# A change to a kernel

A Trainium2 kernel in raw Bass. Each change is traced through the code before it is run; then its result is given, and at the end why.

## The inputs

The reference program's inputs, by name, type and shape:

~~~text
x: float32 [625, 768]
src: int32 [20625]
dst: int32 [20625]
L0_gnn_W: float32 [768, 768]
L0_gnn_b: float32 [768]
L0_mix_W_qkv: float32 [768, 2304]
L0_mix_W_proj: float32 [768, 768]
L0_mix_b_proj: float32 [768]
L0_mix_proj_mat: float32 [266, 64]
L0_ffn_gate_w: float32 [768, 16]
L0_ffn_gate_b: float32 [16]
L0_ffn_fc1_w: float32 [16, 768, 1536]
L0_ffn_fc1_b: float32 [16, 1536]
L0_ffn_ln_w: float32 [16, 1536]
L0_ffn_ln_b: float32 [16, 1536]
L0_ffn_fc2_w: float32 [16, 1536, 768]
L0_ffn_fc2_b: float32 [16, 768]
~~~

## The kernel

This version passes the check below. Parts that the changes do not touch are left out, as marked.

~~~python
import math
from contextlib import ExitStack
import concourse.bass as bass
from concourse import mybir
F32 = mybir.dt.float32
F32R = mybir.dt.float32r
BF16 = mybir.dt.bfloat16
F16 = mybir.dt.float16
I32 = mybir.dt.int32
U32 = mybir.dt.uint32
ALU = mybir.AluOpType
ACT = mybir.ActivationFunctionType
AX = mybir.AxisListType
N, D = 625, 768
TP, NT = 125, 5
C = D // 128
EDGES = 20625
ET = EDGES // TP
BUCKETS = NT * NT
# ... lines 20 to 28 left out
H, HD, M = 12, 64, 266
MAIN = 256
TAIL = M - MAIN
# ... lines 32 to 34 left out
E, F = 16, 1536
FC = F // 128
# ... lines 37 to 40 left out
BLOCKS = NT + (E - 1) + (N * TOPK - (E - 1)) // SLOTS
TW = BLOCKS + 2
ROUND = 12582912.0
EXPERT, LAST_OF, NEW_BEFORE = range(3)
# ... lines 45 to 55 left out
def beside(n, third):
    return ET_TILES * (3 * (n - FIRST_BESIDE) + third) // (3 * (LAST_BESIDE - FIRST_BESIDE))
class Chain:
    def __init__(self, eng, sem, base=0):
        self.eng, self.sem, self.base, self.n = eng, sem, base, 0
    def __call__(self, ins):
        ins.then_inc(self.sem, 1)
        self.n += 1
        self.eng.wait_ge(self.sem, self.base + self.n)
def row(v):
    return v.rearrange("(a n) -> a n", a=1)
def rsqrt(dve, link, y, v, eps, half, tmp):
# ... lines 68 to 70 left out
    for _ in range(3):
        if v.shape[-1] == 1:
            link(dve.scalar_tensor_tensor(out=tmp, in0=y, scalar=half, in1=y, op0=ALU.mult, op1=ALU.mult))
        else:
            link(dve.tensor_tensor(tmp, y, y, ALU.mult))
            link(dve.tensor_tensor(tmp, tmp, half, ALU.mult))
        link(dve.scalar_tensor_tensor(out=y, in0=tmp, scalar=1.5, in1=y, op0=ALU.subtract, op1=ALU.mult))
def gps_kernel(nc, x, src, dst, gnn_w, gnn_b, w_qkv, w_proj, b_proj, proj_mat, gate_w, gate_b,
               fc1_w, fc1_b, ln_w, ln_b, fc2_w, fc2_b, out, xn2_dram, table_dram,
               edge_dram, region_dram, bias1_dram, bias2_dram):
    ctx = ExitStack()
    with ctx:
        base0 = (nc.sbuf_base + 31) // 32 * 32
        def at(name, offset, shape, dt=F32):
            return nc.alloc_sbuf_tensor_at(name, shape, dt, offset=base0 + offset)
        KB6 = F * 4
        w1hi = at("w1hi", 0, [128, C, F], F32R)
        w1lo = at("w1lo", 6 * KB6, [128, C, F], F32R)
        w2hi = at("w2hi", 12 * KB6, [128, FC, D], F32R)
        w2lo = at("w2lo", 18 * KB6, [128, FC, D], F32R)
        w1raw = at("w1raw", 6 * KB6, [128, C, F])
        w2raw = at("w2raw", 18 * KB6, [128, FC, D])
        LOOP = 27 * KB6
        xg = at("xg", LOOP, [128, D])
        xthi = at("xthi", LOOP + 3072, [128, C, 128], F32R)
        xtlo = at("xtlo", LOOP + 6144, [128, C, 128], F32R)
        hid = at("hid", LOOP + 9216, [128, F])
        hthi = at("hthi", LOOP + 15360, [128, FC, 128], F32R)
        htlo = at("htlo", LOOP + 21504, [128, FC, 128], F32R)
        ysb = at("ysb", LOOP + 27648, [128, D])
        endhi = at("endhi", 0, [128, FC, 128], F32R)
        endlo = at("endlo", 6144, [128, FC, 128], F32R)
        SMALL = LOOP + 30720 + 3104
        wraw = {"k": at("wk", 0, [128, C, D]), "v": at("wv", 18432, [128, C, D]),
                "q": at("wq", 150016, [128, C, D]), "h": at("wg", 55296, [128, C, D])}
        wlow = {"k": at("wklo", 0, [128, C, D], F32R), "v": at("wvlo", 18432, [128, C, D], F32R),
                "q": at("wqlo", 150016, [128, C, D], F32R), "h": at("wglo", 55296, [128, C, D], F32R)}
# ... lines 108 to 120 left out
        xn = at("xn", 162560, [TP, NT, D])
        xhi = at("xhi", 88832, [128, C, N + 1], F32R)
        xlo = at("xlo", 73728, [128, C, N + 1], F32R)
        ao = at("ao", 88832, [TP, NT, D])
        hs = at("hs", 89088, [TP, NT, D])
        xn2 = at("xn2", 73728, [TP, NT, D])
# ... lines 127 to 132 left out
        hrow = at("hrow", 168448, [TP, NT, D])
        wp = at("wp", 150016, [128, C, D])
        xs = at("xs", 184320, [TP, NT, D])
# ... lines 136 to 142 left out
        bias2 = at("bias2", 28864, [TP, 2, D], F32)
        iota_n = at("iota_n", 183808, [128, TP], F16)
        sq = at("sq", 193536, [128, 2, N])
        ehot = at("ehot", 104192, [TP, BUCKETS, ET], BF16)
# ... lines 147 to 153 stand in the diff
            size = 2 if dt in (BF16, F16) else 4
            t = at(name, m0, shape, dt)
            m0 += (math.prod(shape[1:]) * size + 31) // 32 * 32
# ... lines 157 to 175 left out
        def rt(name, shape, dt=F32):
            nonlocal r0
            size = 4 if dt != BF16 else 2
            t = at(name, r0, shape, dt)
            r0 += (math.prod(shape[1:]) * size + 31) // 32 * 32
            return t
        cmp1 = rt("cmp1", [TP, NT, E, E], BF16)
        cmp2 = rt("cmp2", [TP, NT, E, E], BF16)
        bcmp = rt("bcmp", [128, TW, E])
        sc = rt("sc", [TP, NT, E])
        pr = rt("pr", [TP, NT, E])
        mx = rt("mx", [TP, NT])
        rank = rt("rank", [TP, NT, E])
        comb = rt("comb", [TP, NT, E])
        member = rt("member", [TP, NT, E], BF16)
        pos = rt("pos", [TP, NT, E])
        quo = rt("quo", [TP, NT, E])
        pick = rt("pick", [TP, 2, NT, E])
        slotf = rt("slotf", [TP, TOPK, NT])
        total = rt("total", [128, NT, E])
        nblk = rt("nblk", [128, E])
        base = rt("base", [128, E])
        btmp = rt("btmp", [128, E, E])
        biota_i = rt("biota_i", [128, TW], I32)
        biota = rt("biota", [128, TW])
        bsum = rt("bsum", [128, TW])
# ... lines 202 to 208 stand in the diff
        s0 = SMALL
        def small(name, shape, dt=F32):
            nonlocal s0
            size = 2 if dt in (BF16, F16) else 4
            t = at(name, s0, shape, dt)
            s0 += (math.prod(shape[1:]) * size + 31) // 32 * 32
            return t
        assert SMALL >= 184320 + NT * D * 4
        ident = small("ident", [128, 128])
        lnwb = small("lnwb", [128, 2, E, FC])
        lnw, lnb = lnwb[:, 0, :, :], lnwb[:, 1, :, :]
        src_i = at("src_i", s0, [TP, 2, ET], I32)
        ef = at("ef", s0 + 1344, [TP, 2, ET])
# ... lines 222 to 228 stand in the diff
        lnmv = at("lnmv", s0 + 1728, [TP, NT, 2])
        lnrs = at("lnrs", s0 + 1792, [TP, 5, NT])
        sel2 = at("sel2", s0 + 3488, [128, WIDE + 10])
        diag = at("diag", s0 + 2496, [TAILS, H])
        dinv = at("dinv", s0 + 2752, [TP, 5, NT])
        kmax = at("kmax", s0 + 2880, [128, 16])
        rden = at("rden", s0 + 2592, [TP, 2, 6])
        prefix = at("prefix", s0 + 2944, [TP, 128], BF16)
        onesb = at("onesb", s0 + 3200, [TP, 128], BF16)
        kmax5 = kmax[0:TP, 4:4 + 2 * NT]
        s0 += 4096
        table = small("table", [128, TW, 2], I32)
        shared = small("shared", [128, NT, 2], I32)
        sharedf = small("sharedf", [128, NT])
        pair = at("pair", s0, [TP, TOPK, NT, 2], I32)
        slot = at("slot", s0 + 160, [TP, TOPK, NT], U32)
        tri = at("tri", s0 + 256, [128, E, E], BF16)
        s0 += 768
        btab = small("btab", [128, 3, TW + 1], I32)
        st6 = small("st6", [128, 3, 6])
        mv = small("mv", [128, 2])
        rs = small("rs", [128, 4])
        gidx = small("gidx", [128, 1], U32)
        sidx = small("sidx", [128, 2], U32)
        xpad = small("xpad", [128, C])
        ones = small("ones", [128, WIDE])
        assert base0 + s0 <= nc.sbuf_usable_end, (base0 + s0, nc.sbuf_usable_end)
        banks = ctx.enter_context(nc.psum_tensor("banks", [128, 8 * 512], F32))
        bank = [banks[:, 512 * b:512 * b + 512] for b in range(8)]
        hid_ps = bank[0:3]
        tr_ps = bank[3:6]
        y_ps = bank[6:8]
# ... lines 261 to 310 left out
        groups([("at",) + k for k in T8], R8)
# ... lines 312 to 322 left out
        groups([("gate", 0)], [5])
# ... lines 324 to 329 left out
        groups([("gate", 1)], [7])
# ... lines 331 to 334 left out
        def fill(pe, key):
# ... lines 336 to 347 left out
        def sems(names):
            return [sem(n) for n in names.split()]
        ld_x = [sem(f"ld_x{i}") for i in range(NT)]
        ld_idx, ld_bias, ld_proj, ld_gate, ld_ln, ld_wp, ld_eb, ld_gb, ld_table, ld_edges, ld_offs, ld_bf = sems(
            "ld_idx ld_bias ld_proj ld_gate ld_ln ld_wp ld_eb ld_gb ld_table ld_edges ld_offs ld_bf")
        st_x1 = [sem(f"st_x1_{i}") for i in range(NT)]
        st_xn2 = [sem(f"st_xn2_{i}") for i in range(NT)]
        st_padrow, st_pad, st_slot, st_epad, st_offs, st_bias = sems(
# ... lines 356 to 368 stand in the diff
        ld_w1 = [sem(f"ld_w1_{u}") for u in range(C)]
        ld_w2 = [sem(f"ld_w2_{u}") for u in range(C)]
        w1_hi, w2_hi, w1_lo, w2_lo, w1_lo_pool, w2_lo_pool, w1_used, w2_used = sems(
            "w1_hi w2_hi w1_lo w2_lo w1_lo_pool w2_lo_pool w1_used w2_used")
        gidx_ok, gathered, x_turned, xthi_ok, xtlo_ok = sems("gidx_ok gathered x_turned xthi_ok xtlo_ok")
        fc1_ok, gelu_ok, ln_own, ln_ok, h_turned, v_scaled, hthi_ok, htlo_ok = sems(
            "fc1_ok gelu_ok ln_own ln_ok h_turned v_scaled hthi_ok htlo_ok")
        fc2_ok, y_ok, sidx_ok, scattered = sems("fc2_ok y_ok sidx_ok scattered")
# ... lines 377 to 382 left out
        def turn_tokens(pe, name, rows, ready):
            for kind, k in T8:
                ps = fill(pe, (name, kind, k))
                if kind == "c":
# ... lines 387 to 392 left out
                filled(last, (name, kind, k))
        def take_turned(act, name, to):
            for kind, k in T8:
                ps = read(act, (name, kind, k))
                if kind == "c":
# ... lines 398 to 402 left out
                emptied(ins, (name, kind, k))
        def all_turned(eng, name):
            for kind, k in T8:
                taken(eng, (name, kind, k))
# ... lines 407 to 414 left out
        def split_low(dve, name, s):
            dve.wait_ge(half_hi, HALVES.index((name, s)) + 1)
            dve.tensor_tensor(wlow[name][:, :, 384 * s:384 * s + 384], wraw[name][:, :, 384 * s:384 * s + 384],
                              high_half(name, s)[:, :, :].bitcast(F32), ALU.subtract).then_inc(half_lo, 1)
# ... lines 419 to 429 left out
        def split_lo(eng, second, e, units):
            mine = eng.engine == mybir.EngineType.Pool
            low = (w2_lo_pool if mine else w2_lo) if second else (w1_lo_pool if mine else w1_lo)
            for u in units:
                if pools(second, u) == mine:
                    eng.wait_ge(w2_hi if second else w1_hi, C * e + u + 1)
                    eng.tensor_tensor(unit(w2lo if second else w1lo, second, u), unit(w2raw if second else w1raw, second, u),
                                      unit(w2hi if second else w1hi, second, u).bitcast(F32), ALU.subtract).then_inc(low, 1)
# ... lines 438 to 444 left out
        def entry(eng, r, j, top):
            return eng.value_load(btab[0:1, r, bass.ds(j, 1)], min_val=0, max_val=top)
        def block_count(eng, r, less):
            return eng.value_load(btab[0:1, r, TW:TW + 1], min_val=NT + E - 1 - less, max_val=BLOCKS - less)
        def with_first(eng, j, do):
            with eng.If(entry(eng, LAST_OF, j, 1)):
                do(eng, False, entry(eng, EXPERT, j + 1, E - 1))
        def with_second(eng, j, do):
            with eng.If(entry(eng, NEW_BEFORE, j, 1)):
                do(eng, True, entry(eng, EXPERT, j - 1, E - 1))
# ... lines 455 to 460 left out
        def _(sp):
# ... lines 462 to 467 left out
            def load_qkv(name, a):
                sp.dma_start(wraw[name][:, :, :], w_qkv.rearrange("(c p) n -> p c n", c=C)[:, :, a:a + D]).then_inc(ld_w[name], 16)
            load_qkv("v", 2 * D)
            load_qkv("k", D)
            sp.wait_ge(epad_ok, 1)
            sp.dma_start(edge_dram.rearrange("(p w) a -> p w a", p=128), epad[:, :, :].bitcast(I32)).then_inc(st_epad, 16)
            sp.dma_start(bias_f[:, 0:F // 8], fc1_b.rearrange("e (j c) -> (e j) c", j=8)).then_inc(ld_bf, 16)
            sp.dma_start(bias_f[:, F // 8:], fc2_b.rearrange("e (j c) -> (e j) c", j=8)).then_inc(ld_bf, 16)
            done(sp, ("xt", "l", 4))
            sp.wait_ge(eslot_ok, 2)
            load_qkv("q", 0)
# ... lines 479 to 486 stand in the diff
                    sp.dma_start(xs[a:b, i, :], x[TP * i + a:TP * i + b, :]).then_inc(ld_x[i], 16)
            sp.dma_start(wp[:, :, :], w_proj.rearrange("(c p) n -> p c n", c=C)).then_inc(ld_wp, 16)
            fc1_units = fc1_w.rearrange("e (c p) n -> e p c n", c=C)
            fc2_units = fc2_w.rearrange("e (c p) n -> e p c n", c=FC)
            def load(second, e, u):
                if second:
                    sp.dma_start(w2raw[:, 2 * u:2 * u + 2, :], fc2_units[bass.ds(e, 1), :, 2 * u:2 * u + 2, :]
                                 .rearrange("a p c n -> (a p) c n")).then_inc(ld_w2[u], 16)
                else:
                    sp.dma_start(w1raw[:, u, :], fc1_units[bass.ds(e, 1), :, u, :]
# ... lines 497 to 500 left out
            sp.dma_start(bias2[:, 0, :], row(gnn_b).broadcast_to([TP, D])).then_inc(ld_bias, 16)
            sp.dma_start(bias2[:, 1, :], row(b_proj).broadcast_to([TP, D])).then_inc(ld_bias, 16)
# ... lines 503 to 505 left out
            for u in range(3):
                load(True, 0, u)
            sp.dma_start(xn2_dram[N:N + 1, :].rearrange("a (p c) -> (a p) c", p=128), xpad[:, :]).then_inc(st_padrow, 16)
# ... lines 509 to 518 stand in the diff
            sp.dma_start(gateb[:, :], row(gate_b).broadcast_to([TP, E])).then_inc(ld_gb, 16)
            sp.wait_ge(route_const, 2)
            sp.dma_start(table_dram.rearrange("(p w) a -> p w a", p=128), padt[:, :, :]).then_inc(st_pad, 16)
            for i in range(NT):
# ... lines 523 to 533 left out
            nb = sp.value_load(btab[0:1, LAST_OF, TW:TW + 1], min_val=NT + E - 1, max_val=BLOCKS)
            def load_first(j):
                with sp.If(entry(sp, LAST_OF, j, 1)):
                    e = entry(sp, EXPERT, j + 1, E - 1)
                    for u in range(C):
                        sp.wait_ge(w1_used, C * j + u + 1)
                        load(False, e, u)
            def load_second(j):
                with sp.If(entry(sp, NEW_BEFORE, j, 1)):
                    e = entry(sp, EXPERT, j - 1, E - 1)
                    for u in range(C):
                        sp.wait_ge(w2_used, C * j + u + 1)
                        load(True, e, u)
            with sp.Fori(FIXED, nb) as j:
                load_second(j)
                load_first(j)
            load_second(nb)
        @block.gpsimd
        def _(pool):
            pool.iota(iota_i[:, :], [[1, TP]], base=0, channel_multiplier=0)
            pool.iota(etile_i[:, :], [[1, 2]], base=0, channel_multiplier=2).then_inc(iota_ok, 1)
# ... lines 555 to 563 left out
            pool.memset(xlo[:, :, N:N + 1].bitcast(F32), 0.0).then_inc(const_ok, 1)
            pool.wait_ge(const_ok, 1)
            pool.affine_select(out=ident[:, :], in_=ident[:, :], compare_op=ALU.not_equal, fill=1.0, base=0,
                               pattern=[[-1, 128]], channel_multiplier=1)
            pool.affine_select(out=prefix[:, :], in_=prefix[:, :], compare_op=ALU.is_ge, fill=0.0, base=-1,
                               pattern=[[1, 128]], channel_multiplier=-1)
            pool.affine_select(out=tri[:, :, :], in_=tri[:, :, :], compare_op=ALU.is_ge, fill=0.0, base=-1,
                               pattern=[[1, E], [-1, E]], channel_multiplier=0)
            pool.affine_select(out=diag[:, :], in_=diag[:, :], compare_op=ALU.is_ge, fill=0.0, base=0,
                               pattern=[[-TAIL, H]], channel_multiplier=1)
            pool.memset(sel2[0:64, 10:11], 0.5).then_inc(const_ok, 1)
            pool.wait_ge(const_ok, 2)
            pool.memset(sel2[64:128, 11:12], 0.5).then_inc(const_ok, 1)
            pool.wait_ge(const_ok, 3)
            pool.affine_select(out=diag[:, :], in_=diag[:, :], compare_op=ALU.is_ge, fill=0.0, base=TAIL - 1,
                               pattern=[[TAIL, H]], channel_multiplier=-1).then_inc(const_ok, 1)
            pool.wait_ge(const_ok, 4)
            pool.wait_ge(st_epad, 16)
            for k in range(ET):
                for n, (a, b) in enumerate(HALVES_OF_EDGES):
                    if k == a:
                        pool.wait_ge(eslot_ok, n + 1)
                if k >= IN_FLIGHT:
                    pool.wait_ge(st_edges[k % IN_FLIGHT], 16 * (k // IN_FLIGHT))
                pool.indirect_dma_start(out=edge_dram, out_offset=bass.IndirectOffsetOnAxis(ap=eslot[:, k:k + 1], axis=0),
# ... lines 589 to 595 stand in the diff
            pool.tensor_copy(sharedf[:, :], shared[:, :, 0]).then_inc(shared_rows, 1)
            pool.wait_ge(shared_rows, 3)
            pool.affine_select(out=sharedf[:, :], in_=sharedf[:, :], compare_op=ALU.is_ge, fill=float(N), base=TP - 1,
                               pattern=[[0, NT]], channel_multiplier=-1).then_inc(shared_rows, 1)
            pool.wait_ge(shared_rows, 4)
            pool.tensor_copy(shared[:, :, 0], sharedf[:, :]).then_inc(shared_rows, 1)
            done(pool, ("pj", NT - 1, 1))
            pool.memset(gatew[:, C * E:], 0.0).then_inc(gate_pad, 1)
            pool.wait_ge(h_scaled, NT)
# ... lines 605 to 613 stand in the diff
            pool.iota(pair[:, :, :, 0], [[0, TOPK], [TP, NT]], base=0, channel_multiplier=1).then_inc(route_const, 2)
            pool.memset(xg[:, :], 0.0).then_inc(xt_zero, 1)
            pool.wait_ge(shared_rows, 5)
# ... lines 617 to 623 left out
            pool.sem_inc(gidx_ok, NT - 1)
            def gather(b):
                pool.tensor_copy(gidx[:, 0:1], table[:, bass.ds(b, 1), 0]).then_inc(gidx_ok, 1)
                pool.wait_ge(gidx_ok, b)
                pool.sem_inc(passed, 1)
                pool.indirect_dma_start(out=xg[:, :], out_offset=None, in_=xn2_dram,
                                        in_offset=bass.IndirectOffsetOnAxis(ap=gidx[:, 0:1], axis=0)).then_inc(gathered, 16)
# ... lines 631 to 633 left out
            def take_slots(j):
                pool.tensor_copy(sidx[:, :], table[:, bass.ds(j - 1, 1), :].rearrange("p w a -> p (w a)")).then_inc(sidx_ok, 1)
            def scatter(j):
                pool.wait_ge(sidx_ok, j)
                pool.wait_ge(y_ok, j + 1)
                pool.sem_inc(passed, 1)
                pool.indirect_dma_start(out=out, out_offset=bass.IndirectOffsetOnAxis(ap=sidx[:, 0:1], axis=0),
# ... lines 641 to 643 left out
            def low_beside_gelu(j):
                def do(eng, second, e):
                    eng.wait_ge(fc1_ok, 3 * j + 1)
# ... lines 647 to 662 left out
            for k in range(TOPK):
                for i in range(NT):
                    pool.indirect_dma_start(
                        out=table_dram, out_offset=bass.IndirectOffsetOnAxis(ap=slot[:, k, i:i + 1], axis=0),
# ... lines 667 to 673 left out
            gather_after(3)
            scatter(3)
            take_shared(4)
# ... lines 677 to 693 stand in the diff
            pool.wait_ge(gathered, 16 * end)
        @block.vector
        def _(dve):
            link = Chain(dve, dve_own)
            def norm(rows, to, p, own):
                width = rows.shape[-1]
                step = 512 if width % 512 == 0 else 384
                parts = width // step
# ... lines 702 to 704 left out
                dve.sem_inc(passed, 1)
                own(dve.bn_aggr(mv[0:p, :], st6[0:p, 0:parts, :]))
                rsqrt(dve, own, rs[0:p, 3:4], mv[0:p, 1:2], LN_EPS, rs[0:p, 1:2], rs[0:p, 2:3])
                return dve.tensor_scalar(to, rows, mv[0:p, 0:1], rs[0:p, 3:4], ALU.subtract, ALU.mult)
# ... lines 709 to 714 left out
            link(dve.tensor_scalar(eq[:, :, :], eq[:, :, :], ROUND, ROUND, ALU.add, ALU.subtract))
# ... lines 716 to 722 left out
            def run(a, b):
                hot = ehot[:, a:b, :].rearrange("p b k -> p (b k)")
                return dve.tensor_tensor_scan(erun[:, a:b, :].rearrange("p b k -> p (b k)"),
                                              ones[0:TP, 0:1].broadcast_to([TP, (b - a) * ET]), hot,
                                              0.0 if a == 0 else erun[:, a - 1, ET - 1:ET], ALU.mult, ALU.add)
            def bucket_totals():
                link(dve.tensor_copy(elast[:, :], erun[:, :, ET - 1]))
                dve.tensor_copy(etot[:, 0:1], elast[:, 0:1])
                dve.tensor_tensor(etot[:, 1:BUCKETS], elast[:, 1:BUCKETS], elast[:, 0:BUCKETS - 1], ALU.subtract).then_inc(etot_ok, 1)
            def edge_slots():
                ps = read(dve, ("er", 0))
                link(dve.tensor_scalar(etiles[:, :], ps[:, 32:32 + BUCKETS], 1.0 / 128, 127.0 / 128 - 0.5 + 0.5 / 128, ALU.mult, ALU.add))
                link(dve.tensor_scalar(etiles[:, :], etiles[:, :], ROUND, ROUND, ALU.add, ALU.subtract))
                link(dve.tensor_tensor_scan(eend[:, :], ones[:, 0:BUCKETS], etiles[:, :], 0.0, ALU.mult, ALU.add))
                link(dve.tensor_tensor(efrom[:, :], eend[:, :], etiles[:, :], ALU.subtract))
# ... lines 738 to 740 left out
                link(dve.tensor_tensor(efrom[0:TP, 1:BUCKETS], efrom[0:TP, 1:BUCKETS], elast[:, 0:BUCKETS - 1], ALU.subtract))
            def slots_of(a, b):
# ... lines 743 to 749 left out
                link(dve.tensor_scalar(base_of, base_of, ROUND, ROUND, ALU.add, ALU.subtract))
                link(dve.scalar_tensor_tensor(out=value, in0=base_of, scalar=-EDGE_RANGE, in1=value, op0=ALU.mult, op1=ALU.add))
                link(dve.tensor_scalar(quo_of, value, 1.0 / 128, -0.5 - 0.5 / 128, ALU.mult, ALU.add))
                link(dve.tensor_scalar(quo_of, quo_of, ROUND, ROUND, ALU.add, ALU.subtract))
# ... lines 754 to 757 left out
            def tile_regions():
                link(dve.tensor_tensor(etcmp[:, :, :], eend[:, :].unsqueeze(1).broadcast_to([128, 2, BUCKETS]),
                                       etile[:, :].unsqueeze(2).broadcast_to([128, 2, BUCKETS]), ALU.is_le))
# ... lines 761 to 764 left out
                link(dve.tensor_scalar(quarter, quarter, ROUND, ROUND, ALU.add, ALU.subtract))
                link(dve.tensor_scalar(quarter, quarter, 512.0 - 4 * TP, None, ALU.mult))
                link(dve.scalar_tensor_tensor(out=at_column, in0=region, scalar=float(TP), in1=quarter, op0=ALU.mult, op1=ALU.add))
                dve.tensor_copy(eoffs[:, :], at_column).then_inc(eoffs_ok, 1)
# ... lines 769 to 778 stand in the diff
                dve.tensor_tensor(oh[:, n % RING, :, :, :], iota_r[:, :, :].unsqueeze(1).broadcast_to([128, BATCH, TP, 2]),
                                  ecode[:, BATCH * n:BATCH * n + BATCH, :].unsqueeze(2).broadcast_to([128, BATCH, TP, 2]),
                                  ALU.is_equal).then_inc(oh_ready, 1)
# ... lines 782 to 786 left out
            def x_lower(kind, k):
                dve.wait_ge(xhi_ok, T8.index((kind, k)) + 1)
                ps = bank[plan[("xt", kind, k)][0]]
                if kind == "c":
                    ins = dve.tensor_tensor(xlo[:, k, 0:4 * TP], ps[:, 0:4 * TP], xhi[:, k, 0:4 * TP].bitcast(F32), ALU.subtract)
                else:
                    n = min(C, k + 4) - k
                    ins = dve.tensor_tensor(xlo[:, k:k + n, 4 * TP:N], ps[:, 0:n * TP].rearrange("p (c t) -> p c t", t=TP),
                                            xhi[:, k:k + n, 4 * TP:N].bitcast(F32), ALU.subtract)
                emptied(ins, ("xt", kind, k))
# ... lines 797 to 799 left out
            dve.sem_inc(passed, 1)
# ... lines 801 to 809 left out
            dve.wait_ge(const_ok, 1)
            link(run(0, 8))
            for kind, k in T8[:C]:
                x_lower(kind, k)
            split_low(dve, "h", 0)
            for kind, k in T8[C:]:
                x_lower(kind, k)
# ... lines 817 to 830 left out
            def square(name, o):
# ... lines 832 to 836 left out
                elif n >= 2:
                    dve.wait_ge(sq_used, n - 1 if n <= C else n - 2)
                of = kt if name == "k" else qt
                dve.tensor_tensor(sq[:, n % 2, :], of[:, o, :], of[:, o, :], ALU.mult).then_inc(sq_ok, 1)
# ... lines 841 to 858 left out
            dve.tensor_scalar(nbias[:, 2, :], nbias[:, 0, :], -1.0, kmax[0:TP, 1:2], ALU.mult, ALU.subtract).then_inc(kbias_ok, 1)
# ... lines 860 to 870 left out
            def q_bias(i, p):
# ... lines 872 to 876 left out
                dve.tensor_tensor(nbias[:, 3, n:n + 2], nbias[:, 3, n:n + 2], nbias[:, 1, n:n + 2],
                                  ALU.subtract).then_inc(qbias_ok, 1)
            def q_features(i, g):
# ... lines 880 to 884 left out
                dve.tensor_scalar(q1tail[:, i % 2, heads, :], q1[i % 2][:, heads, MAIN:M], FEAT_EPS, ratio,
                                  ALU.add, ALU.mult).then_inc(q1_ok, 1)
            squares_to(("sqq", 0), 1)
            taken(dve, ("sqq", 0))
            for g in range(2):
                ps = read(dve, ("kvt", g))
                dve.wait_ge(const_ok, 4)
# ... lines 892 to 917 left out
            dve.tensor_copy(iota_r[:, :, :], iota_n[:, :].unsqueeze(2).broadcast_to([128, TP, 2])).then_inc(iota_r_ok, 1)
# ... lines 919 to 952 left out
            for n in range(1, COUNT_BANKS, 2):
                width = min(4, BUCKETS - 4 * n) * TP
                dve.tensor_copy(adj[:, 4 * TP * n:4 * TP * n + width], bank[n][0:TP, 0:width]).then_inc(adj_ok, 1)
# ... lines 956 to 975 left out
            def x1_and_norm(i):
# ... lines 977 to 982 left out
                dve.sem_inc(x1_ok, 1)
                norm(xs[:, i, :], xn2[:, i, :], TP, link).then_inc(xn2_ok, 1)
            def x_low_shared():
                dve.wait_ge(xthi_ok, 1)
                dve.wait_ge(xt_zero, 1)
                dve.tensor_tensor(xtlo[:, :, 0:TP], xn2t[:, 0, :, :], xthi[:, :, 0:TP].bitcast(F32), ALU.subtract).then_inc(xtlo_ok, 1)
            def x_low(b):
# ... lines 990 to 992 left out
                dve.tensor_tensor(xtlo[:, 4:6, :].rearrange("p c t -> p (c t)"), tr_ps[1][:, 0:256],
                                  xthi[:, 4:6, :].rearrange("p c t -> p (c t)").bitcast(F32), ALU.subtract).then_inc(xtlo_ok, 1)
            STEPS = 11
            def hidden_low(j, hi=hthi, lo=htlo):
                dve.wait_ge(hthi_ok, j)
                dve.tensor_tensor(lo[:, :, :].rearrange("p c t -> p (c t)"), hid[:, :],
                                  hi[:, :, :].rearrange("p c t -> p (c t)").bitcast(F32), ALU.subtract).then_inc(htlo_ok, 1)
# ... lines 1000 to 1007 left out
            def scores():
# ... lines 1009 to 1012 left out
                dve.tensor_tensor(sc[:, :, :], sc[:, :, :], mx[:, :].unsqueeze(2).broadcast_to([TP, NT, E]),
                                  ALU.subtract).then_inc(sc_ok, 1)
# ... lines 1015 to 1043 left out
            def slots():
# ... lines 1045 to 1056 left out
                dve.wait_ge(route_const, 2)
# ... lines 1058 to 1076 left out
                dve.tensor_tensor(btab[:, LAST_OF, TW:TW + 1], base[:, E - 1:E], nblk[:, E - 1:E], ALU.add).then_inc(btab_ok, 1)
# ... lines 1078 to 1109 left out
            nb = dve.value_load(btab[0:1, LAST_OF, TW:TW + 1], min_val=NT + E - 1, max_val=BLOCKS)
            end = block_count(dve, EXPERT, 1)
# ... lines 1112 to 1125 left out
        def _(act):
# ... lines 1127 to 1131 left out
            for n, of in enumerate((ln_w, ln_b)):
                act.dma_start(lnrow[:, 2 * n:2 * n + 2, :],
                              of.rearrange("(t e) (c p) -> (e c) t p", t=2, c=FC)).then_inc(ld_ln, 16)
            ps = read(act, ("pt", 0))
            emptied(act.activation(projt[:, :], ps[:, 0:M], ACT.Copy), ("pt", 0))
            act.wait_ge(const_ok, 1)
            act.activation(xhi[:, :, N], xpad[:, :], ACT.Copy)
            act.wait_ge(norm_ok, 1)
            for i in (0, 2, 4):
                act.wait_ge(ld_x[i], 32)
                act.activation(xn[:, i, :], xs[:, i, :], ACT.Identity, scale=lnrs[:, 3, i:i + 1],
                               bias=lnrs[:, 4, i:i + 1]).then_inc(xn_ok, 1)
# ... lines 1144 to 1194 left out
            act.wait_ge(st_bias, 32)
# ... lines 1196 to 1209 left out
            def q_exp(i, p):
                for h in (2 * p, 2 * p + 1):
                    n = H * i + h
                    ps = read(act, ("ddq", i, h))
                    act.wait_ge(qbias_ok, H // 2 * i + p + 1)
                    emptied(act.activation(q1[i % 2][:, h, :], ps[0:TP, 0:M], ACT.Exp, bias=nbias[:, 3, n:n + 1]), ("ddq", i, h))
            def take_pair(i, p):
                ps = read(act, ("q1t", i, p))
                n = H // 2 * i + p
                if n >= 2:
                    act.wait_ge(q1t_used, n - 1)
# ... lines 1221 to 1248 left out
            for n in range(0, COUNT_BANKS, 2):
                width = min(4, BUCKETS - 4 * n) * TP
                act.activation(adj[:, 4 * TP * n:4 * TP * n + width], bank[n][0:TP, 0:width], ACT.Copy).then_inc(adj_ok, 1)
# ... lines 1252 to 1275 left out
            def gelu(j):
                for n in range(3):
                    act.wait_ge(fc1_ok, 3 * j + n + 1)
                    act.activation(hid[:, 512 * n:512 * n + 512], hid_ps[n][:, :], ACT.Gelu).then_inc(gelu_ok, 1)
# ... lines 1280 to 1283 left out
            def weigh(j):
                act.wait_ge(fc2_ok, j)
                act.wait_ge(sidx_ok, j)
                act.activation(ysb[:, 0:384], y_ps[0][:, 0:384], ACT.Copy, scale=sidx[:, 1:2].bitcast(F32))
                act.activation(ysb[:, 384:768], y_ps[1][:, 0:384], ACT.Copy, scale=sidx[:, 1:2].bitcast(F32)).then_inc(y_ok, 1)
            act.sem_inc(y_ok, 1)
# ... lines 1290 to 1325 left out
            nb = act.value_load(btab[0:1, LAST_OF, TW:TW + 1], min_val=NT + E - 1, max_val=BLOCKS)
            end = block_count(act, EXPERT, 1)
# ... lines 1328 to 1341 left out
            act.wait_ge(htlo_ok, end)
# ... lines 1343 to 1351 left out
        def _(pe):
            pe.wait_ge(const_ok, 3)
# ... lines 1354 to 1367 left out
            def half_square(name, o, i):
                key, n = (("sqk", 0), o) if name == "k" else (("sqq", 0), C + o)
                first, last_one = o == 0 and i == 0, o == C - 1 and i == NT - 1
# ... lines 1371 to 1400 left out
            def columns_times(name, o, squares=None):
                half, place = o // 3, 128 * (o % 3)
                if place == 0:
                    wait_half(pe, name, half)
# ... lines 1405 to 1465 left out
            def attend(i, p):
# ... lines 1467 to 1474 left out
                last.then_inc(q1t_used, 1)
# ... lines 1476 to 1482 left out
            for i in range(NT):
                pe.wait_ge(q1_ok, 2 * i + 1)
                turn_pair(i, 0)
                for p in range(H // 2):
                    if p == 2:
                        pe.wait_ge(q1_ok, 2 * i + 2)
# ... lines 1489 to 1501 left out
            pe.wait_ge(const_ok, 3)
# ... lines 1503 to 1505 left out
            def counts_begin():
# ... lines 1507 to 1509 left out
                for n in range(COUNT_BANKS):
                    width = min(4, BUCKETS - 4 * n) * TP
# ... lines 1512 to 1516 left out
            def count(a, b):
                for t in range(a, b):
# ... lines 1519 to 1524 left out
                    last = pe.matmul(banks[0:TP, bass.ds(where[t % OFFSETS], TP)], made[:, :, 0], made[:, :, 1],
# ... lines 1526 to 1532 left out
            def project_out(n):
# ... lines 1534 to 1536 left out
                ps = fill(pe, ("pj", i, s))
                for c in range(C):
# ... lines 1539 to 1542 left out
                    if FIRST_BESIDE <= n < LAST_BESIDE and c % 2:
                        count(beside(n, c // 2), beside(n, c // 2 + 1))
# ... lines 1545 to 1547 left out
            ps = fill(pe, ("deg", 0))
# ... lines 1549 to 1553 left out
            def messages(i):
                for s in range(2):
                    ps = fill(pe, ("gnn", i, s))
# ... lines 1557 to 1561 left out
            def turn_xn2(i):
                for s, n in ((0, 4), (1, 2)):
                    ps = fill(pe, ("x2", i, s))
                    pe.wait_ge(xn2_ok, i + 1)
                    for c in range(n):
                        last = pe.transpose(ps[:, c * TP:c * TP + TP], xn2[:, i, 128 * (4 * s + c):128 * (4 * s + c) + 128], ident[0:TP, 0:TP])
                    filled(last, ("x2", i, s))
            def gate(i):
                g, place = (0, i) if i < GATES_TOGETHER else (1, i - GATES_TOGETHER)
                ps = fill(pe, ("gate", g)) if place == 0 else bank[plan[("gate", g)][0]]
                for s in range(2):
                    taken(pe, ("x2", i, s))
                for c in range(C):
                    last = pe.matmul(ps[0:TP, GATE * place:GATE * place + GATE], xn2t[:, i % 2, c, :], gatew[:, E * c:E * c + GATE],
                                     start=c == 0, stop=c == C - 1)
                if i in (GATES_TOGETHER - 1, NT - 1):
                    filled(last, ("gate", g))
# ... lines 1579 to 1581 left out
            turn_xn2(0)
            pe.wait_ge(ld_gate, 16)
            pe.wait_ge(gate_pad, 1)
            gate(0)
            turn_xn2(1)
            messages(3)
            gate(1)
            turn_xn2(2)
# ... lines 1590 to 1592 left out
                    last = pe.transpose(tr_ps[c // 4][:, 128 * (c % 4):128 * (c % 4) + 128], xg[:, 128 * c:128 * c + 128], ident[:, :])
                last.then_inc(x_turned, 1)
            def turn_h(j):
                pe.wait_ge(ln_ok, j)
# ... lines 1597 to 1606 stand in the diff
                        beside[c]()
                    wait_split(pe, False, e, c)
                    for k, (a, w) in enumerate(((xthi, w1hi), (xthi, w1lo), (xtlo, w1hi))):
                        for n in range(3):
# ... lines 1611 to 1618 stand in the diff
                    if c in beside:
                        beside[c]()
                    if c % 2 == 0:
                        wait_split(pe, True, e, c // 2)
# ... lines 1623 to 1633 stand in the diff
                pe.wait_ge(y_ok, 2)
                ps = fill(pe, ("cnt", 0))
                filled(pe.matmul(ps[:, 0:NT * E], onesb[:, :], member[:, :, :].rearrange("p i e -> p (i e)"),
                                 start=True, stop=True), ("cnt", 0))
                ps = fill(pe, ("pos", 0))
                filled(pe.matmul(ps[0:TP, 0:NT * E], prefix[:, 0:TP], member[:, :, :].rearrange("p i e -> p (i e)"),
# ... lines 1640 to 1648 stand in the diff
            def turn_and_enter(j, e, beside={}):
                pe.wait_ge(xtlo_ok, j + 1)
                turn_h(j)
                fc1(j, e, beside)
# ... lines 1653 to 1659 stand in the diff
            taken(pe, ("gate", 1))
            leave(1, 0)
            turn_and_enter(2, 0)
# ... lines 1663 to 1665 left out
            leave(2, 0)
            turn_and_enter(3, 0)
            leave(3, 0)
            pe.wait_ge(btab_ok, 1)
            nb = pe.value_load(btab[0:1, LAST_OF, TW:TW + 1], min_val=NT + E - 1, max_val=BLOCKS)
            end = block_count(pe, EXPERT, 1)
# ... lines 1672 to 1686 stand in the diff
        "L0_ffn_ln_b", "L0_ffn_fc2_w", "L0_ffn_fc2_b"]
def kernel(**inputs):
    import numpy as np
# ... lines 1690 to 1693 left out
    for name in _INS:
        a = np.ascontiguousarray(inputs[name])
        arrays[f"in_{name}"] = a
        args.append(nc.dram_tensor(f"in_{name}", a.shape, mybir.dt.from_np(a.dtype), kind="ExternalInput").ap())
    out = nc.dram_tensor("out", (N, D), F32, kind="ExternalOutput").ap()
    xn2_dram = nc.dram_tensor("xn2_dram", (N + 1, D), F32, kind="Internal").ap()
# ... lines 1700 to 1707 stand in the diff
~~~

## The check

Each version is built for the chip and then run in the instruction-level simulator with its race detector on. The run must end, and the outputs must be finite and agree with the reference within bounds. A version can fail by a data race, a semaphore race, a deadlock, NaN or inf, wrong values, a read of memory that it has not written, or a refusal by the build. The simulator fills memory that was never written with NaN and refuses most reads of bytes that still belong to an earlier tile.

## Change 1, to the kernel above

~~~diff
--- before.py
+++ after.py
@@ -147,7 +147,7 @@
         erun = at("erun", 150016, [TP, BUCKETS, ET], BF16)
         epos = at("epos", 36864, [TP, BUCKETS, ET])
         bias_f = at("bias_f", 53376, [128, (F + D) // 8])
-        bias_s = at("bias_s", 36864, [128, 3, (F + D) // 8], BF16)
+        bias_s = at("bias_s", 36864, [128, 2, (F + D) // 8], F32R)
         m0 = 112448
         def mid(name, shape, dt=F32):
             nonlocal m0
@@ -202,7 +202,8 @@
         gateb = rt("gateb", [TP, E])
         gatew = rt("gatew", [128, C * E + GATE - E])
         padt = rt("padt", [128, TW, 2], I32)
-        selw = rt("selw", [128, E], BF16)
+        selw = rt("selw", [128, E])
+        sel_now = rt("sel_now", [128, 2, 128], F32R)
         assert r0 <= LOOP, r0 - LOOP
         prow = at("prow", 177920, [MC, 3, 2 * HD])
         lnrow = at("lnrow", 177920 + 1536, [LR, 4, 128])
@@ -222,7 +223,8 @@
         eq = at("eq", s0 + 2688, [TP, 2, ET])
         epair = at("epair", s0, [TP, ET, 2])
         eslot = at("eslot", s0 + 1344, [TP, ET], U32)
-        bsplit = small("bsplit", [128, F + D], BF16)
+        bsplit = small("bsplit", [128, 512 + 384], F32R)
+        s0 += 1024
         projt = at("projt", s0, [128, M])
         nbias = at("nbias", s0 + 1472, [TP, 4, 60])
         lnst = at("lnst", s0 + 1472, [TP, NT, 2, 6])
@@ -356,13 +358,13 @@
             "st_padrow st_pad st_slot st_epad st_offs st_bias")
         st_edges = [sem(f"st_edges{n}") for n in range(IN_FLIGHT)]
         ld_w = {name: sem(f"ld_w_{name}") for name in "hvkq"}
-        const_ok, route_const, sel_ok, dve_own, passed = sems("const_ok route_const sel_ok dve_own passed")
+        const_ok, route_const, sel_ok, sel_ready, biased, dve_own, passed = sems("const_ok route_const sel_ok sel_ready biased dve_own passed")
         iota_ok, norm_ok, xn_ok, xn_dve, xhi_ok, x_biased, h_scaled = sems("iota_ok norm_ok xn_ok xn_dve xhi_ok x_biased h_scaled")
         iota_r_ok, epad_ok, etot_ok, eslot_ok, eoffs_ok, bias_ok, eye_ok, oh_ready, oh_free, counted, adj_ok, adjsum_ok = sems(
             "iota_r_ok epad_ok etot_ok eslot_ok eoffs_ok bias_ok eye_ok oh_ready oh_free counted adj_ok adjsum_ok")
         half_hi, half_lo, vones_ok, sq_ok, sq_used, kmax_ok, kbias_ok, kexp_ok, k1_ok = sems(
             "half_hi half_lo vones_ok sq_ok sq_used kmax_ok kbias_ok kexp_ok k1_ok")
-        qbias_ok, q1_ok, q1t_used, bsplit_zero = sems("qbias_ok q1_ok q1t_used bsplit_zero")
+        qbias_ok, q1_ok, q1t_used = sems("qbias_ok q1_ok q1t_used")
         gate_pad, shared_rows, shared_ok, xt_zero = sems("gate_pad shared_rows shared_ok xt_zero")
         x1_ok, xn2_ok, sc_ok, ex_ok, member_ok, slots_ok, btab_ok = sems(
             "x1_ok xn2_ok sc_ok ex_ok member_ok slots_ok btab_ok")
@@ -479,8 +481,8 @@
             sp.wait_ge(eoffs_ok, 1)
             sp.dma_start(region_dram.rearrange("(p w) -> p w", p=128), eoffs[:, :]).then_inc(st_offs, 16)
             sp.wait_ge(bias_ok, 1)
-            sp.dma_start(bias1_dram.rearrange("g e (j c) -> (e j) g c", j=8), bias_s[:, :, 0:F // 8]).then_inc(st_bias, 16)
-            sp.dma_start(bias2_dram.rearrange("g e (j c) -> (e j) g c", j=8), bias_s[:, :, F // 8:]).then_inc(st_bias, 16)
+            sp.dma_start(bias1_dram.rearrange("g e (j c) -> (e j) g c", j=8), bias_s[:, :, 0:F // 8].bitcast(F32)).then_inc(st_bias, 16)
+            sp.dma_start(bias2_dram.rearrange("g e (j c) -> (e j) g c", j=8), bias_s[:, :, F // 8:].bitcast(F32)).then_inc(st_bias, 16)
             done(sp, ("sqq", 0))
             for i in range(NT):
                 for a, b in ((0, 112), (112, TP)):
@@ -509,10 +511,14 @@
             edges_stored(sp)
             sp.dma_start(etab[:, :, :].bitcast(I32), edge_dram.rearrange("(p w) a -> p w a", p=128)).then_inc(ld_edges, 16)
             sp.wait_ge(st_bias, 32)
-            sp.wait_ge(bsplit_zero, 1)
-            for g in range(3):
-                sp.dma_start(bsplit[32 * g:32 * g + E, 0:F], bias1_dram[g, :, :]).then_inc(ld_eb, 16)
-                sp.dma_start(bsplit[32 * g:32 * g + E, F:F + D], bias2_dram[g, :, :]).then_inc(ld_eb, 16)
+            def bias_rows(group, column, of):
+                for half in range(2):
+                    a = 32 * group + E * half
+                    sp.dma_start(bsplit[a:a + E, column:column + of.shape[-1]].bitcast(F32), of[half, :, :]).then_inc(ld_eb, 16)
+            for group in range(3):
+                bias_rows(group, 0, bias1_dram[:, :, 512 * group:512 * group + 512])
+            bias_rows(3, 0, bias2_dram[:, :, 0:384])
+            bias_rows(0, 512, bias2_dram[:, :, 384:D])
             done(sp, ("pj", NT - 1, 1))
             sp.dma_start(gatew[:, 0:C * E].rearrange("p (c n) -> p c n", c=C),
                          gate_w.rearrange("(c p) n -> p c n", c=C)).then_inc(ld_gate, 16)
@@ -589,7 +595,6 @@
                                         in_=epair[:, k, :].bitcast(I32), in_offset=None).then_inc(st_edges[k % IN_FLIGHT], 16)
             split_lo(pool, False, 0, range(C))
             edges_stored(pool)
-            pool.memset(bsplit[:, :], 0.0).then_inc(bsplit_zero, 1)
             pool.iota(shared[:, :, 0], [[TP, NT]], base=0, channel_multiplier=1).then_inc(shared_rows, 1)
             pool.memset(shared[:, :, 1], 0).then_inc(shared_rows, 1)
             pool.wait_ge(shared_rows, 2)
@@ -605,9 +610,20 @@
             pool.memset(xthi[:, :, TP:128].bitcast(F32), 0.0)
             pool.memset(xtlo[:, :, TP:128].bitcast(F32), 0.0).then_inc(xt_zero, 1)
             pool.memset(selw[:, :], 0.0).then_inc(sel_ok, 1)
-            for g in range(3):
+            for g in range(128 // E):
                 pool.wait_ge(sel_ok, g + 1)
-                pool.affine_select(out=selw[:, :], in_=selw[:, :], compare_op=ALU.not_equal, fill=1.0, base=-32 * g, pattern=[[-1, E]], channel_multiplier=1).then_inc(sel_ok, 1)
+                pool.affine_select(out=selw[:, :], in_=selw[:, :], compare_op=ALU.not_equal, fill=1.0, base=-E * g,
+                                   pattern=[[-1, E]], channel_multiplier=1).then_inc(sel_ok, 1)
+            pool.wait_ge(sel_ok, 1 + 128 // E)
+            pool.sem_inc(sel_ready, 6)
+            def select(n, e):
+                pool.tensor_copy(sel_now[:, n, :], selw[:, bass.ds(e, 1)].broadcast_to([128, 128])).then_inc(sel_ready, 1)
+            def select_after(j, e, e_next):
+                pool.wait_ge(biased, j + 1)
+                select(0, e_next)
+                select(1, e)
+            select(0, 0)
+            select(1, 0)
             pool.iota(biota_i[:, :], [[1, TW]], base=0, channel_multiplier=0)
             pool.iota(padt[:, :, 0], [[0, TW]], base=N, channel_multiplier=0)
             pool.memset(padt[:, :, 1], 0)
@@ -677,17 +693,20 @@
             pool.wait_ge(btab_ok, 1)
             nb = pool.value_load(btab[0:1, LAST_OF, TW:TW + 1], min_val=NT + E - 1, max_val=BLOCKS)
             low_beside_gelu(NT - 1)(pool, False, 1)
+            select_after(NT - 1, 0, 1)
             gather_after(NT - 1)
             scatter(NT - 1)
             take_shared(NT)
             end, rest = block_count(pool, EXPERT, 1), block_count(pool, NEW_BEFORE, 2)
             with pool.Fori(NT, rest) as j:
                 with_first(pool, j, low_beside_gelu(j))
+                select_after(j, entry(pool, EXPERT, j, E - 1), entry(pool, EXPERT, j + 1, E - 1))
                 gather_after(j)
                 scatter(j)
                 take_slots(j + 1)
             with pool.Fori(rest, nb) as j:
                 with_first(pool, j, low_beside_gelu(j))
+                select_after(j, entry(pool, EXPERT, j, E - 1), entry(pool, EXPERT, j + 1, E - 1))
                 scatter(j)
                 take_slots(j + 1)
             scatter(nb)
@@ -769,10 +788,7 @@
             def split_biases():
                 dve.wait_ge(ld_bf, 32)
                 link(dve.tensor_copy(bias_s[:, 0, :], bias_f[:, :]))
-                link(dve.tensor_tensor(bias_f[:, :], bias_f[:, :], bias_s[:, 0, :], ALU.subtract))
-                link(dve.tensor_copy(bias_s[:, 1, :], bias_f[:, :]))
-                link(dve.tensor_tensor(bias_f[:, :], bias_f[:, :], bias_s[:, 1, :], ALU.subtract))
-                dve.tensor_copy(bias_s[:, 2, :], bias_f[:, :]).then_inc(bias_ok, 1)
+                dve.tensor_tensor(bias_s[:, 1, :], bias_f[:, :], bias_s[:, 0, :].bitcast(F32), ALU.subtract).then_inc(bias_ok, 1)
             def one_hots(n):
                 if n >= RING:
                     dve.wait_ge(oh_free, n - RING + 1)
@@ -1597,10 +1613,19 @@
                 for c in range(FC):
                     last = pe.transpose(tr_ps[c // 4][:, 128 * (c % 4):128 * (c % 4) + 128], hid[:, 128 * c:128 * c + 128], ident[:, :])
                 last.then_inc(h_turned, 1)
-            def bias(ps, e, a, b):
-                return pe.matmul(ps, selw[:, bass.ds(e, 1)].broadcast_to([128, 128]), bsplit[:, a:b],
-                                 start=False, stop=True)
-            def fc1(j, e, beside={}):
+            def bias(ps, n, group, column, first):
+                width = ps.shape[-1]
+                a = 32 * group
+                return pe.matmul(ps, sel_now[a:a + 32, n, :], bsplit[a:a + 32, column:column + width],
+                                 start=first, stop=not first)
+            def hidden_bias():
+                for n in range(3):
+                    last = bias(hid_ps[n][:, :], 0, n, 0, False)
+                    last.then_inc(fc1_ok, 1)
+            def out_bias():
+                bias(y_ps[0][:, 0:384], 1, 3, 0, True)
+                return bias(y_ps[1][:, 0:384], 1, 0, 512, True)
+            def fc1(j, e, beside={}, enters=True):
                 pe.wait_ge(xtlo_ok, j + 1)
                 for c in range(C):
                     if c in beside:
@@ -1611,8 +1636,13 @@
                             last = pe.matmul(hid_ps[n][:, :], a[:, c, :], w[:, c, 512 * n:512 * n + 512],
                                              start=c == 0 and k == 0, stop=False)
                     last.then_inc(w1_used, 1)
-                for n in range(3):
-                    bias(hid_ps[n][:, :], e, 512 * n, 512 * n + 512).then_inc(fc1_ok, 1)
+                if enters:
+                    pe.wait_ge(y_ok, j)
+                hidden_bias()
+                if enters:
+                    out_bias().then_inc(biased, 1)
+                else:
+                    pe.sem_inc(biased, 1)
             def fc2(j, e, high=hthi, low=htlo, beside={}):
                 pe.wait_ge(htlo_ok, j)
                 for c in range(FC):
@@ -1623,11 +1653,11 @@
                     for k, (a, w) in enumerate(((high, w2hi), (high, w2lo), (low, w2hi))):
                         for s in range(2):
                             last = pe.matmul(y_ps[s][:, 0:384], a[:, c, :], w[:, c, 384 * s:384 * s + 384],
-                                             start=c == 0 and k == 0, stop=False)
+                                             start=False, stop=c == FC - 1 and k == 2)
+                    if c == FC - 1:
+                        last.then_inc(fc2_ok, 1)
                     if c % 2:
-                        last.then_inc(w2_used, 1)
-                bias(y_ps[0][:, 0:384], e, F, F + 384)
-                bias(y_ps[1][:, 0:384], e, F + 384, F + D).then_inc(fc2_ok, 1)
+                        pe.sem_inc(w2_used, 1)
             pe.sem_inc(w2_used, 2 * C)
             def places():
                 pe.wait_ge(member_ok, 1)
@@ -1640,9 +1670,9 @@
                                  start=True, stop=True), ("pos", 0))
             for s in range(2):
                 taken(pe, ("gnn", 2, s))
-            pe.wait_ge(sel_ok, 4)
-            pe.wait_ge(ld_eb, 96)
-            fc1(0, 0, {2: lambda: gate(2), 4: lambda: turn_xn2(3)})
+            pe.wait_ge(sel_ready, 8)
+            pe.wait_ge(ld_eb, 160)
+            fc1(0, 0, {2: lambda: gate(2), 4: lambda: turn_xn2(3)}, enters=False)
             gate(3)
             turn_x(1)
             messages(4)
@@ -1653,7 +1683,6 @@
             def leave(j, e_before):
                 pe.wait_ge(v_scaled, j)
                 turn_x(j + 1)
-                pe.wait_ge(y_ok, j)
                 fc2(j, e_before)
             taken(pe, ("gate", 0))
             turn_and_enter(1, 0, {3: lambda: turn_xn2(4), 5: lambda: gate(4)})
@@ -1672,15 +1701,18 @@
             with pe.Fori(FIXED, end) as j:
                 e_before = entry(pe, EXPERT, j - 1, E - 1)
                 e = entry(pe, EXPERT, j, E - 1)
+                pe.wait_ge(sel_ready, 2 * j)
                 turn_and_enter(j, e)
                 leave(j, e_before)
             def turn_last():
                 pe.wait_ge(v_scaled, end)
                 turn_h(nb)
+            pe.wait_ge(sel_ready, 2 * end)
             turn_and_enter(end, E - 1)
-            pe.wait_ge(y_ok, end)
             fc2(end, entry(pe, EXPERT, end - 1, E - 1), beside={END_TURN_AT: turn_last})
             pe.wait_ge(y_ok, nb)
+            pe.wait_ge(sel_ready, 2 * nb)
+            out_bias()
             fc2(nb, E - 1, endhi, endlo)
 _INS = ["x", "src", "dst", "L0_gnn_W", "L0_gnn_b", "L0_mix_W_qkv", "L0_mix_W_proj", "L0_mix_b_proj",
         "L0_mix_proj_mat", "L0_ffn_gate_w", "L0_ffn_gate_b", "L0_ffn_fc1_w", "L0_ffn_fc1_b", "L0_ffn_ln_w",
@@ -1700,8 +1732,8 @@
     table_dram = nc.dram_tensor("table_dram", (128 * TW, 2), I32, kind="Internal").ap()
     edge_dram = nc.dram_tensor("edge_dram", (128 * ET_TILES, 2), I32, kind="Internal").ap()
     region_dram = nc.dram_tensor("region_dram", (256,), I32, kind="Internal").ap()
-    bias1_dram = nc.dram_tensor("bias1_dram", (3, E, F), BF16, kind="Internal").ap()
-    bias2_dram = nc.dram_tensor("bias2_dram", (3, E, D), BF16, kind="Internal").ap()
+    bias1_dram = nc.dram_tensor("bias1_dram", (2, E, F), F32, kind="Internal").ap()
+    bias2_dram = nc.dram_tensor("bias2_dram", (2, E, D), F32, kind="Internal").ap()
     gps_kernel(nc, *args, out, xn2_dram, table_dram, edge_dram, region_dram, bias1_dram, bias2_dram)
     r = run_bass_kernel_spmd(nc, [arrays], core_ids=[0])
     return r.results[0]["out"]
~~~

### Trace

1. The hunks in order.
- `bias_s`: BF16 [128,3,288] (1728 B) becomes F32R [128,2,288] (2304 B) at 36864.
- `selw` becomes F32; new `sel_now` [128,2,128] F32R, 1024 B.
- `bsplit` becomes F32R [128,896], 3584 B, followed by `s0 += 1024`.
- Semaphores `sel_ready` and `biased` come in; `bsplit_zero` and its memset go.
- SP stores and loads the biases as F32, in ten DMAs.
- Pool builds an eight-group `selw`, then `select` and `select_after` fill `sel_now`.
- `split_biases` makes two parts instead of three.
- PE: `bias` contracts 32 rows. `out_bias` opens y banks 6 and 7 inside `fc1`. `fc2` uses `start=False`, and `w2_used` is raised by `pe.sem_inc`. The `y_ok` waits move from before `fc2` into `fc1`.
- `bias1_dram` and `bias2_dram` become (2,E,·) F32.

2. Space. `bsplit` was 2304*2 = 4608 B; now 3584 + 1024 = 4608 B, so later addresses stay. `bias_s` ends at 39168, inside the epos range 36864..53364 and before `bias_f` at 53376. The `w1raw` unit 0 range 36864..43008 covered the old bytes and covers the new ones. `rt` grows by 32 + 1024 B under `assert r0 <= LOOP`. Its starting `r0` is left out, so no total can be formed.

3. Is every `bsplit` byte that is read also written? `bias_rows(group, 0, ...)` writes rows 32g..32g+15 (high) and 32g+16..32g+31 (low), columns 0:512, for g = 0, 1, 2. Group 3 takes columns 0:384 and group 0 takes 512:896. The reads are `hid_ps[n]` with group n, width 512, then y0 from group 3 column 0 and y1 from group 0 column 512, both width 384. All are covered without a memset. Five calls of two DMAs give 160, which `pe.wait_ge(ld_eb, 160)` requires in full. The F32 bitcast of `bsplit` keeps these DMAs cast-free, as a DMA from SP must be.

4. Selection. `base=-E * g` for g = 0..7 puts 1.0 where p - 16g - e = 0, so p mod 16 = e picks both high and low rows. `sel_ok` goes to 1 + 8 = 9 and the wait asks 9. `sem_inc(sel_ready, 6)` plus two copies gives 8, matching `pe.wait_ge(sel_ready, 8)`. `select_after(4, 0, 1)` brings 10 = 2*5, which trip j = 5 waits for. After j = nb-1 it is 8 + 2(nb-4) = 2nb, the last wait. Slot 1 holds the expert of block j-1 when `fc1(j)` runs `out_bias`, and slot 0 that of j.

5. Can Pool overwrite `sel_now` under a matmul? `pool.wait_ge(biased, j + 1)` waits on the increment attached to the last `out_bias` matmul of `fc1(j)`. Matmuls complete in program order, so the hidden ones have finished too. For j = 0 the increment is a bare `sem_inc`, but Pool's first `select_after` needs 5. The final `out_bias` needs `sel_ready` 2nb, and `fc1(end)` raises `biased` to nb first, so there is no cycle.

6. Accumulation in the y banks. `out_bias` uses `start=True` in each bank and `fc2` adds with `start=False`; the `has_written` bits set by the bias make the additions correct, if nothing else enters banks 6 and 7 between them. The old y contents are protected by `pe.wait_ge(y_ok, j)` in `fc1(j)`, which means `weigh(j-1)` is done. A 32-row operand at start 0, 32, 64 or 96 is a legal row tile.

7. Does something else hold banks 6 or 7 when `out_bias` first runs? `groups([("gate", 1)], [7])` places the second gate group in bank 7, and `y_ps = bank[6:8]` makes `y_ps[1]` bank 7. First trip: `turn_and_enter(1, 0, {3: turn_xn2(4), 5: gate(4)})`. At c = 5 `gate(4)` finishes the group with `filled(last, ("gate", g))`. Then come nine `fc1` matmuls, `pe.wait_ge(y_ok, 1)`, three hidden biases, and `out_bias`, whose second matmul writes bank 7 columns 0:384 on all 128 partitions with `start=True`.

8. Does a line before it wait for the reader of gate group 1? `taken(pe, ("gate", 1))` is the line after `turn_and_enter(1, ...)`, before `leave(1, 0)`. Formerly the first y write was in `leave(1, 0)`, behind that wait. Now it comes ahead. `y_ok >= 1` is met by `act.sem_inc(y_ok, 1)`, which concerns no gate reader; `taken(pe, ("gate", 0))` covers the other group. `xtlo_ok`, `ln_ok` and `sel_ready` were waited for before `gate(4)` finished, so they cannot cover a read of its result.

9. Overlap: the group starts at place 0, columns 0:GATE, so its results lie in columns 0:384. The engine that evacuates the gate scores waits for `filled`, then reads bank 7 rows 0:125 while PE may be overwriting it. Nothing orders the two. The Trainium skill's PSUM page says that two engines on one bank and quadrant at once collide, whatever the addresses. This is an unordered access.

10. `places()` waits for `y_ok` 2 before filling ("cnt", 0) and ("pos", 0). Their banks and its call site are left out, so whether they also fall between `out_bias(2)` and `fc2(2)` cannot be settled.

11. `w2_used`: `last.then_inc(w2_used, 1)` became `pe.sem_inc(w2_used, 1)`. The skill's PSUM page states that a sequencer increment fires once earlier instructions are dispatched, not complete. SP's `load_second` waits `w2_used` C*j+u+1 and writes `w2raw`, the same bytes as `w2lo`, which those matmuls may still be reading. This is a second unordered access, depending on how the increment is modelled.

12. Ranking: the gate collision comes first, in block 1, before any dynamic block. It is unordered on every schedule, and the race detector should report it before final values are compared. If PE wins in practice the routing scores would be wrong as well. The `w2_used` hazard is of the same kind. The forecast is a data race on PSUM bank 7.

Verdict before the run: it fails with a data race (chance of passing: 5 in 100).

### Result

The version failed with a data race.

~~~text
PsumBankConflict: PSUM bank conflict (core 0): DVE READ(banks) and the earlier PE WRITE(banks) both use PSUM bank 7, partitions 0-31, and nothing orders them: the earlier instruction is PE instruction #1929 and engine DVE is only synchronized with PE instructions through #1915.
Prior Instruction I-8824 :  PE Matmult out=[dt.float32@banks_set+3584:[[4096, 128], [1, 384]]] in=[dt.float32r@bsplit_168_set+512:[[896, 32], [1, 384]], dt.float32r@sel_now_158_set+128:[[256, 32], [1, 128]]] start_tensor_calc=True stop_tensor_calc=False tile_size=(32, 128) tile_position=(0, 0)  update:S[biased]++1
Current Instruction I-2797 : DVE TensorTensor wait:S[ld_gb]>=16 out=[dt.float32@sc_137_set+64:[[80, 125], [1, 16]]] in=[dt.float32@banks_set+3584:[[4096, 125], [1, 16]], dt.float32@gateb_154_set:[[16, 125], [1, 16]]] op=AluOpType.add  update:S[free7]++1
~~~

## Trying a fix

Steps 7 to 9 found it: PE #1929 is the `out_bias` matmul from `fc1(1)` on bank 7, before `taken(pe, ("gate", 1))`; DVE, synchronized through #1915, still reads gate scores. Blocks 1 and 2 (step 10's `places()`) need `out_bias` beside `fc2`; step 11's `w2_used` needs completion increments.

~~~diff
--- before.py
+++ after.py
@@ -1637,8 +1637,7 @@
                                              start=c == 0 and k == 0, stop=False)
                     last.then_inc(w1_used, 1)
+                hidden_bias()
                 if enters:
                     pe.wait_ge(y_ok, j)
-                hidden_bias()
-                if enters:
                     out_bias().then_inc(biased, 1)
                 else:
@@ -1657,6 +1656,8 @@
                     if c == FC - 1:
                         last.then_inc(fc2_ok, 1)
-                    if c % 2:
+                        pe.wait_ge(fc2_ok, j)
                         pe.sem_inc(w2_used, 1)
+                    elif c % 2:
+                        last.then_inc(w2_used, 1)
             pe.sem_inc(w2_used, 2 * C)
             def places():
@@ -1677,21 +1678,24 @@
             turn_x(1)
             messages(4)
-            def turn_and_enter(j, e, beside={}):
+            def turn_and_enter(j, e, beside={}, enters=True):
                 pe.wait_ge(xtlo_ok, j + 1)
                 turn_h(j)
-                fc1(j, e, beside)
-            def leave(j, e_before):
+                fc1(j, e, beside, enters)
+            def leave(j, e_before, opens=False):
                 pe.wait_ge(v_scaled, j)
                 turn_x(j + 1)
+                if opens:
+                    pe.wait_ge(y_ok, j)
+                    out_bias()
                 fc2(j, e_before)
             taken(pe, ("gate", 0))
-            turn_and_enter(1, 0, {3: lambda: turn_xn2(4), 5: lambda: gate(4)})
+            turn_and_enter(1, 0, {3: lambda: turn_xn2(4), 5: lambda: gate(4)}, enters=False)
             taken(pe, ("gate", 1))
-            leave(1, 0)
-            turn_and_enter(2, 0)
+            leave(1, 0, opens=True)
+            turn_and_enter(2, 0, enters=False)
             places()
             taken(pe, ("cnt", 0))
             taken(pe, ("pos", 0))
-            leave(2, 0)
+            leave(2, 0, opens=True)
             turn_and_enter(3, 0)
             leave(3, 0)
~~~

In blocks 1 and 2 the y banks open after the gate wait and `places()`, where `fc2` used to open them. `biased` still counts one per block, and slot 1 selects expert 0 throughout. `fc2_ok` reaches j before PE's wait, so that wait cannot block forever, and no byte of space is added. Waiting for `y_ok` after `hidden_bias` restores the old order. Remaining risk lies in left-out code: `EXPERT` at index nb and `unit` offsets. Chance of passing: 77 in 100.

The patched version passed the check.

The run confirms that the patched order passes; the patched version was not run on a chip. The patch cures the bank 7 fault. It gives up the early output bias in blocks 1 and 2, and PE now waits for the last matmul of each `fc2`. The try's statement that `fc2_ok` reaches j before PE's wait is not exact: the matmul that raises it is issued before the wait and may complete during it, which is why the wait orders something and still cannot block forever. Block 2's move guessed at the left-out call and banks of `places()`. No run tested it, the moved `y_ok` wait or the `w2_used` hunk alone.

## Why change 1 failed

The deciding rule is that, where a bank is handed from one group to another, the old group's read must be ordered before the new group's first write if both touch the same 32-partition quadrant of the bank, whichever columns each touches. In the passing kernel the first write to the y banks in block 1 was in `leave(1, 0)`, after the `taken` line, so the order of the lines protected bank 7.

The code leaves the accesses unordered. The Trainium skill's PSUM page says a TensorE write and a VectorE read in one bank and quadrant at once raise `PSUM_COLLISION` and can return wrong data. On a chip the scores could come out wrong if the two overlap, or if the PE write lands before the read (not run).

The trace in hindsight. The trace's verdict was right. Steps 7 to 9 decided it: they give the bank, the early write and the late `taken`, and the message and the passing repair bear them out. Recounted and holding: `sel_ready` 8 and then 2nb, `ld_eb` 160, 4608 B kept, nine matmuls after `gate(4)`.

Step 11's bare `pe.sem_inc(w2_used, 1)` was not reported, and no run shows whether the check would have refused it. The patched version lacks the hazard: units 0 to 4 raise `w2_used` from their last matmul, and the last unit raises it only after PE has waited for its own `fc2_ok`.

Step 10 rests on left-out lines, and the result does not settle it, since the patched version opens the y banks late in block 2 as well. The `r0` sum in step 2 also stayed open; the build evidently accepted it. Step 1's count of ten DMAs fits only the loads of the biases; two more DMAs store them.

To carry over. When the first write of an accumulation group moves earlier, list every other user of that PSUM bank in the same quadrants and check that its accesses are still ordered before the new first write, especially in the first blocks, where setup work shares the bank.
